# A change to a kernel

A Trainium2 kernel in raw Bass. Each change is traced through the code before it is run; then its result is given, and at the end why.

## The inputs

From the reference program:

~~~python
kernel_name = 'mk_gnn_resnorm_d1_gnn_r8_658456'
_drawn_inputs = setup_inputs
def setup_inputs(seed: int=0):
    np.random.seed(seed)
    _w = jnp.asarray
    def _rec_inputs():
        import jax
        import jax.numpy as jnp
        _gk = jax.random.key(seed)
        x = -0.0005121 + 1.001 * jax.random.normal(jax.random.fold_in(_gk, 1), (12500, 64), jnp.float32)
        src = jax.random.randint(jax.random.fold_in(_gk, 2), (400000,), 0, 12500, jnp.int32)
        dst = jnp.minimum((12500 * jax.random.uniform(jax.random.fold_in(_gk, 3), (400000,)) ** 2.0).astype(jnp.int32), 99999)
        _o = jnp.argsort(dst, stable=True)
        src = src[_o]
        dst = dst[_o]
        edge_attr_64 = -9.77346e-05 + 0.999888 * jax.random.normal(jax.random.fold_in(_gk, 12), (400000, 64), jnp.float32)
        return (x, src, dst, edge_attr_64)
    x, src, dst, edge_attr_64 = _rec_inputs()
    def _L0_gnn_setup():
        import jax, jax.numpy as jnp
        import numpy as np
        N_NODES = 6250
        N_EDGES = 100000
        NDIM_IN = 64
        EDIM = 64
        NDIM_OUT = 64
        key = jax.random.key(seed)
        ks = jax.random.split(key, 8)
        def xav(k, shape):
            fan_in, fan_out = (shape[0], shape[-1])
            std = np.sqrt(2.0) * np.sqrt(2.0 / (fan_in + fan_out))
            return jax.random.normal(k, shape, dtype=jnp.float32) * std
        return {'nfeats': jax.random.normal(ks[0], (N_NODES, NDIM_IN), dtype=jnp.float32), 'efeats': jax.random.normal(ks[1], (N_EDGES, EDIM), dtype=jnp.float32), 'W_ne': xav(ks[2], (NDIM_IN + EDIM, NDIM_OUT)), 'W_attn': xav(ks[3], (2 * NDIM_IN + EDIM, 1)), 'b_attn': jnp.zeros((1,), dtype=jnp.float32), 'W_out': xav(ks[4], (NDIM_IN + NDIM_OUT, NDIM_OUT)), 'src': jax.random.randint(ks[5], (N_EDGES,), 0, N_NODES, dtype=jnp.int64 if jax.config.jax_enable_x64 else jnp.int32), 'dst': jax.random.randint(ks[6], (N_EDGES,), 0, N_NODES, dtype=jnp.int64 if jax.config.jax_enable_x64 else jnp.int32)}
    _L0_gnn_all = _L0_gnn_setup()
    _L0_gnn_in = {k: v for k, v in _L0_gnn_all.items() if k in ('W_ne', 'W_attn', 'b_attn', 'W_out')}
    del _L0_gnn_all
    return {'x': x, 'src': src, 'dst': dst, 'edge_attr_64': edge_attr_64, 'L0_gnn_W_ne': _L0_gnn_in['W_ne'], 'L0_gnn_W_attn': _L0_gnn_in['W_attn'], 'L0_gnn_b_attn': _L0_gnn_in['b_attn'], 'L0_gnn_W_out': _L0_gnn_in['W_out']}
def setup_inputs(seed=0):
    import zlib
    import numpy as np
    out = dict(_drawn_inputs(seed))
    spreads = {}
    factors = {}
    for name, (base, spread) in spreads.items():
        noise = np.random.default_rng([zlib.crc32(name.encode()), seed]).standard_normal(out[name].shape)
        drawn = base * np.exp(spread * noise) if base else spread * noise
        out[name] = jnp.asarray(drawn.astype(out[name].dtype))
    for name, factor in factors.items():
        out[name] = (out[name] * factor).astype(out[name].dtype)
    return out
~~~

## The kernel

This version passes the check below. Parts that the changes do not touch are left out, as marked.

~~~python
from contextlib import ExitStack
import concourse.bass as bass
from concourse import mybir
F32 = mybir.dt.float32
I32 = mybir.dt.int32
U32 = mybir.dt.uint32
ALU = mybir.AluOpType
ACT = mybir.ActivationFunctionType
AX = mybir.AxisListType.X
AXY = mybir.AxisListType.XY
P = 128
J = 8
ST = P * J
RING = 10
LAG = 3
BEHIND = 2
AHEAD = 3
F = 64
XW = F + 1
EF_AT = 528
ONE_PAST = EF_AT + 8 * F
SLOT = 1056
AW = 2 * XW
SLOPE = 0.01
EPS = 1e-5
FAR = 2.0 ** 48
UNSEEN = 1e24
KEEP = 1e30
TINY = 1e-30
CB = 14
def graph_attention(nc, x, src, dst, ef, w_ne, w_att, b_att, w_out, out):
    N, E = x.shape[0], src.shape[0]
    NB = -(-N // P)
    NL = N - (NB - 1) * P
    NT = -(-E // ST)
    PL = (E - (NT - 1) * ST) // J
    TURNS = (NT - 1) // RING
    PAIRS = NB // 2
    YT = YS = 7
    TC = -(-NT // P)
    OCT = NB // 8
    NR = NB - 8 * OCT
# ... lines 43 to 47 left out
    with ctx:
        def sb(name, shape, dt=F32):
            return ctx.enter_context(nc.sbuf_tensor(name, shape, dt))
        def ps(name, shape, dt=F32):
            return ctx.enter_context(nc.psum_tensor(name, shape, dt))
        def sem(name):
            return ctx.enter_context(nc.semaphore(name))
        bounds_i = nc.dram_tensor("bounds_i", (TC * P, 2), I32, kind="Internal").ap()
        bounds_f = nc.dram_tensor("bounds_f", (TC * P, 2), F32, kind="Internal").ap()
        scores = nc.dram_tensor("scores", (2, ST), F32, kind="Internal").ap()
        ident = sb("ident", [P, P])
# ... lines 59 to 63 left out
        ba = sb("ba", [P, 1])
# ... lines 65 to 74 left out
        acc = sb("acc", [P, (NB + 1) * AW])
        accv = acc[:, :].rearrange("p (b f) -> p b f", f=AW)
        accz = acc[:, :].rearrange("p (b k w) -> p b k w", k=2, w=XW)
        node = sb("node", [P, NB + 1, 3])
        V = sb("V", [P, RING * SLOT + (J - 1) * XW + 2 * (EF_AT - J + 1) - SLOT])
        Vs = V[:, 0:RING * SLOT].rearrange("p (s w) -> p s w", w=SLOT)
        Vx = Vs[:, :, 0:J * XW].rearrange("p s (j w) -> p s j w", w=XW)
# ... lines 82 to 89 left out
        half = sb("half", [P, NT, 2])
# ... lines 91 to 96 left out
        u = sb("u", [P, 2, J])
        um = sb("um", [P, ST])
        e1 = sb("e1", [P, ST])
        zb = sb("zb", [P, ST])
        zT = dbc[:, :, :].bitcast(F32)
        pT = sb("pT", [P, 2, 512])
        nbias = sb("nbias", [P, 1])
        wnode = sb("wnode", [P, 3])
        slopes = sb("slopes", [P, 3])
        bounds = sb("bounds", [P, 3])
        cmax = sb("cmax", [P, 1])
        nn = sb("nn", [P, 1])
        ebias = sb("ebias", [P, 3])
        alpha = sb("alpha", [P, LAG + 1, 2])
        rl = sb("rl", [P, NB])
        mean = sb("mean", [P, 8])
        var = sb("var", [P, NB])
        rstd = sb("rstd", [P, NB])
        raw = acc[:, :].bitcast(I32)
        dst_t = raw[:, 0:TC * ST].rearrange("p (c e) -> p c e", c=TC)
        psE = ps("psE", [P, ST])
        psS = ps("psS", [P, ST])
        psT = ps("psT", [P, 2, 512])
        psG = ps("psG", [P, 512])
        psM = ps("psM", [P, 512])
        wa_v = psM[:, 0:2 * F].rearrange("p (k f) -> p k f", f=F)
# ... lines 123 to 136 left out
        lowf_in = sem("lowf_in")
# ... lines 138 to 152 left out
        y_ready = sem("y_ready")
        y_copied = sem("y_copied")
        v_free = [sem(f"v_free{s}") for s in range(RING)]
        sq_done = sem("sq_done")
        e_done = sem("e_done")
        mx_done = sem("mx_done")
        tr = [sem("tr0"), sem("tr1")]
        pt = [sem("pt0"), sem("pt1")]
        agg_half = sem("agg_half")
        agg_done = sem("agg_done")
        pt_clear = sem("pt_clear")
        merged = sem("merged")
        node_set = sem("node_set")
        wn0 = sem("wn0")
        wn1 = sem("wn1")
        prod_done = sem("prod_done")
        cmax_done = sem("cmax_done")
        nbias_done = sem("nbias_done")
        bounds_done = sem("bounds_done")
        nn_done = sem("nn_done")
        ebias_done = sem("ebias_done")
        scaled = sem("scaled")
        u_done = sem("u_done")
        all_merged = sem("all_merged")
# ... lines 177 to 180 left out
        o_read = sem("o_read")
# ... lines 182 to 190 left out
        def width(o):
            return 8 if not isinstance(o, int) or 0 <= o < OCT else NR if o == OCT else 0
        def octets(engine, octet, late):
            for o in range(4):
                octet(o, o % 2)
            with engine.Fori(2, OCT // 2) if OCT > 4 else ExitStack() as i:
                if OCT > 4:
                    octet(2 * i, 0)
                    octet(2 * i + 1, 1)
            for o in range(max(4, OCT), OCT + 1 + late):
                octet(o, o % 2)
        block = ctx.enter_context(nc.Block())
        def edge_rows(dram, t):
            return dram[bass.ds(t * ST, ST)] if not isinstance(t, int) else dram[t * ST:(t + 1) * ST]
# ... lines 205 to 207 left out
            def load_src(t, s):
                sp.dma_start(srcs[:, s, :], edge_rows(src, t).rearrange("(p j) -> p j", j=J).bitcast(U32)).then_inc(idx_in[s], 16)
            def load_ef(t, s):
                sp.dma_start(Ve[:, s, :, :], (ef[bass.ds(t * ST, ST), :]).rearrange("(p j) f -> p j f", j=J)).then_inc(ef_in[s], 16)
            def load_dst(t, r):
                sp.dma_start(dbc[:, r, :], edge_rows(dst, t).rearrange("(a e) -> a e", a=1).broadcast_to((P, ST))).then_inc(d_in[r], 16)
            def store_scores(n, r):
                sp.wait_ge(u_done, n + 1)
                sp.dma_start(scores[r, :].rearrange("(p j) -> p j", j=J), u[:, r, :]).then_inc(u_out, 16)
            def spread_scores(n, r):
                sp.wait_ge(u_out, 16 * n + 16)
                sp.dma_start(ubc[:, r, :], scores[r:r + 1, :].broadcast_to((P, ST))).then_inc(u_in[r], 16)
# ... lines 220 to 251 left out
            def step(k, s):
                t, n, r = RING * k + s, RING * k + (s - RING + LAG + 2), (s + LAG) % 2
                store_scores(n, r)
                load_dst(n, r)
                spread_scores(n, r)
                if not isinstance(k, int) or s + AHEAD < RING:
                    ahead = (s + AHEAD) % RING
                    sp.wait_ge(h_in[ahead], 16 * J * (k + (1 if s + AHEAD >= RING else 0)))
                    load_src(t + AHEAD, ahead)
                sp.wait_ge(v_free[s], k + (1 if s >= RING - BEHIND else 0))
                load_ef(t, s)
# ... lines 263 to 298 left out
        def _(pool):
# ... lines 300 to 308 left out
            def gather(s, n):
                for j in range(J):
                    nc.gpsimd.indirect_dma_start(Vx[0:n, s, j, 0:F], None, x[:, :],
                                                 bass.IndirectOffsetOnAxis(ap=srcs[0:n, s, j:j + 1], axis=0)).then_inc(h_in[s], 16)
# ... lines 313 to 331 left out
            def octet(o, par):
                w = width(o)
                pool.wait_ge(z_turned, 2 * o + 2)
                nc.gpsimd.tensor_tensor((e1, zb)[par][:, 0:w * P].rearrange("p (b k f) -> p b k f", k=2, f=F), accz[:, bass.ds(8 * o, w), :, 0:F],
                                        rl[:, bass.ds(8 * o, w)].unsqueeze(2).unsqueeze(3).broadcast_to((P, w, 2, F)), ALU.mult).then_inc(z_ready, 1)
            octets(pool, octet, 0)
        @block.scalar
        def _(act):
# ... lines 340 to 365 left out
            def y_pair(n):
                act.wait_ge(y_ready, n + 2)
                nc.scalar.copy(xsT[:, :], xT_y)
                nc.scalar.copy(y1[:, bass.ds(2 * n, 2), :].rearrange("p b f -> p (b f)"), y_out).then_inc(y_copied, 1)
            def x_pair(n):
                nc.scalar.copy(xs[:, :], xt[:, bass.ds(2 * n, 2), :].rearrange("p b f -> p (b f)")).then_inc(xs_ready, 1)
# ... lines 372 to 376 left out
            block_of = [act.alloc_register(f"b_{i}_before_act") for i in range(LAG + 1)]
            slots = [act.alloc_register(f"alpha_slot{i}_act") for i in range(LAG + 1)]
            spare = act.alloc_register("alpha_slot_spare_act")
            act.reg_mov(g, 1)
            for i in range(LAG + 1):
                act.reg_mov(slots[i], i)
                act.reg_mov(block_of[i], 0)
            def weights_out(G, i):
                act.wait_ge(tr[i], G + i)
                act.wait_ge((agg_half, agg_done)[i], G + i)
                nc.scalar.copy(pT[:, i, :], psT[:, i, :]).then_inc(pt[i], 1)
            def rescale(G):
                bb = act.snap(block_of[LAG - 1], min_val=0, max_val=NB - 1)
                sl = act.snap(slots[LAG - 1], min_val=0, max_val=LAG)
                act.wait_ge(lowf_in, 16)
                act.wait_ge(merged, G + 1)
                for i in range(2):
                    row = accv[:, bass.ds(bb + i, 1), :].rearrange("p a f -> p (a f)")
                    last = nc.scalar.mul(row, row, alpha[:, bass.ds(sl, 1), i])
                last.then_inc(scaled, 1)
            def pass_on():
                act.reg_mov(spare, act.snap(slots[LAG]))
                for i in range(LAG, 0, -1):
                    act.reg_mov(block_of[i], act.snap(block_of[i - 1]))
                    act.reg_mov(slots[i], act.snap(slots[i - 1]))
                act.reg_mov(slots[0], act.snap(spare))
                act.reg_add(g, g, 1)
            def supertile(k, s, ahead):
                t = RING * k + s
                act.reg_mov(low_block, act.snap(coming[0]))
                act.reg_mov(count, act.snap(coming[1]))
                first = act.snap(low_block, min_val=0, max_val=NB - 1)
                windows = act.snap(count, min_val=1, max_val=NB)
                if ahead:
                    act.wait_ge(d_in[s % 2], 16 * (RING // 2 * k + s // 2) + 16)
                else:
                    act.wait_ge(d_in[s % 2], 16 * (t // 2) + 32)
                with act.Fori(0, windows) as w:
                    G = act.snap(g)
                    act.reg_mov(block_of[0], first + w)
                    act.wait_ge(lowf_in, 16)
                    nc.scalar.activation(nbias[:, :], nidbias[:, bass.ds(t, 1)], ACT.Identity, bias=wshift[:, bass.ds(w, 1)]).then_inc(nbias_done, 1)
                    act.wait_ge(nbias_done, G)
                    nc.scalar.activation(psS[:, :], dbc[:, s % 2, :], ACT.Square, bias=nbias[:, 0:1], scale=FAR).then_inc(sq_done, 1)
                    rescale(G)
                    act.wait_ge(nn_done, G)
                    nc.scalar.activation(ebias[:, :], wnode[:, :], ACT.Identity, bias=nn[:, 0:1], scale=-1.0).then_inc(ebias_done, 1)
                    act.wait_ge(lowf_in, 16)
                    act.wait_ge(ebias_done, G)
                    nc.scalar.activation(alpha[:, bass.ds(act.snap(slots[0], min_val=0, max_val=LAG), 1), :].rearrange("p a k -> p (a k)"),
                                         half[:, bass.ds(t, 1), :].rearrange("p a k -> p (a k)"), ACT.Exp, scale=ebias[:, 2:3])
                    nc.scalar.activation(psE[:, :], um[:, :], ACT.Exp, bias=ebias[:, 1:2], scale=SLOPE)
                    nc.scalar.activation(zb[:, :], um[:, :], ACT.Exp, bias=ebias[:, 0:1]).then_inc(e_done, 1)
                    weights_out(G, 0)
                    weights_out(G, 1)
                    pass_on()
                if ahead:
                    act.load(coming, trip[0:1, bass.ds(2 * t + 2, 2)])
# ... lines 435 to 456 left out
            def octet(o, par):
                w, w1, w3 = width(o), width(o - 1), width(o - 3)
                if w3:
                    blk3 = bass.ds(8 * (o - 3), w3)
                    act.wait_ge(var_done, o - 2)
                    nc.scalar.activation(rstd[:, blk3], var[:, blk3], ACT.Sqrt).then_inc(std_ready, 1)
                for i in range(-(-w // 4)):
                    m = min(4, w - 4 * i)
                    act.wait_ge(z_turned, 2 * o + i + 5)
                    if i == 0:
                        act.wait_ge(o_ready, o + 1)
                    nc.scalar.copy(zT[:, par, 512 * i:512 * i + m * P], psT[:, i, 0:m * P]).then_inc(z_copied, 1)
                if w1:
                    act.wait_ge(cen_done, o)
                    nc.scalar.activation(ubc[:, 1 - par, 0:w1 * F].rearrange("p (b f) -> p b f", f=F), y0[:, bass.ds(8 * (o - 1), w1), :],
                                         ACT.Square).then_inc(sq_ready, 1)
            octets(act, octet, 3)
        @block.vector
        def _(dve):
            steps = [0]
            def step(ins):
                steps[0] += 1
                ins.then_inc(dve_step, 1)
                dve.wait_ge(dve_step, steps[0])
# ... lines 481 to 484 left out
            nc.vector.memset(Vs[:, :, ONE_PAST:ONE_PAST + 1], 0.0)
            nc.vector.memset(node[:, :, 2:3], UNSEEN)
            nc.vector.memset(node[:, NB:NB + 1, 0:2], 0.0)
            nc.vector.memset(alpha[:, :, :], 1.0)
            nc.vector.memset(slopes[:, 0:1], -1.0)
            nc.vector.memset(slopes[:, 1:2], -SLOPE)
            nc.vector.memset(slopes[:, 2:3], 0.0)
# ... lines 492 to 495 left out
            def dot(b, n, w, dest):
                step(nc.vector.tensor_tensor(prod[:, 0:n * F].rearrange("p (b f) -> p b f", f=F), xt[:, b:b + n, 0:F],
                                             wa[:, w * F:(w + 1) * F].unsqueeze(1).broadcast_to((P, n, F)), ALU.mult))
                return nc.vector.tensor_reduce(dest, prod[:, 0:n * F].rearrange("p (b f) -> p b f", f=F), AX, ALU.add)
# ... lines 500 to 519 left out
                if b + n == NB:
                    dve.wait_ge(xr_in, 16)
                step(dot(b, n, 1, node[:, b:b + n, 0]))
            step(nc.vector.tensor_scalar(node[:, 0:NB, 0], node[:, 0:NB, 0], ba[:, 0:1], -1.0, ALU.add, ALU.mult))
            step(nc.vector.tensor_scalar(node[:, 0:NB, 1], node[:, 0:NB, 0], SLOPE, None, ALU.mult))
            def edge_product(s):
                for k, rows in enumerate((Vx[:, s, :, 0:F], Ve[:, s, :, :])):
                    last = nc.vector.tensor_tensor(prod[:, k * J * F:(k + 1) * J * F].rearrange("p (j f) -> p j f", f=F), rows,
                                                   wa_v[:, k:k + 1, :].broadcast_to((P, J, F)), ALU.mult)
                return last
            def edge_score(i):
                return nc.vector.tensor_reduce(u[:, i, :], prod[:, :].rearrange("p (k j f) -> p j k f", k=2, f=F), AXY, ALU.add)
# ... lines 532 to 548 left out
            step(nc.vector.tensor_scalar(keep[:, :, :], half[:, :, :], -KEEP, KEEP, ALU.mult, ALU.add))
            dve.wait_ge(wz_copied, 1)
            nc.vector.memset(psG[:, :], 0.0).then_inc(agg_done, 1)
            nc.vector.memset(pT[:, :, :], 0.0).then_inc(pt_clear, 1)
            nc.vector.memset(psE[:, :], 0.0)
            step(nc.vector.memset(zb[:, :], 0.0))
            nc.vector.memset(psT[:, 1, :], 0.0).then_inc(tr[1], 1)
            dve.sem_inc(e_done, 1)
            dve.sem_inc(scaled, 1)
            dve.sem_inc(merged, 1)
            dve.wait_ge(acc_cleared, 2)
            dve.sem_inc(node_set, 1)
            dve.wait_ge(trip_in, 16)
# ... lines 562 to 573 left out
            def merge(G):
                tb = dve.snap(tile_of[LAG], min_val=0, max_val=NT - 1)
                bb = dve.snap(block_of[LAG], min_val=0, max_val=NB - 1)
                dve.wait_ge(scaled, G)
                dve.wait_ge(agg_done, G)
                for i in range(2):
                    row = accv[:, bass.ds(bb + i, 1), :].rearrange("p a f -> p (a f)")
                    last = nc.vector.scalar_tensor_tensor(row, psG[:, 0:AW], half[:, bass.ds(tb, 1), i], row, ALU.mult, ALU.add)
                last.then_inc(merged, 1)
            def weigh(G):
                dve.wait_ge(e_done, G)
                dve.wait_ge(tr[1], G)
                nc.vector.tensor_tensor(e1[:, :], zb[:, :], psE[:, :], ALU.max).then_inc(mx_done, 1)
            def pass_on():
                for i in range(LAG, 0, -1):
                    dve.reg_mov(tile_of[i], dve.snap(tile_of[i - 1]))
                    dve.reg_mov(block_of[i], dve.snap(block_of[i - 1]))
                dve.reg_add(g, g, 1)
            def supertile(k, s, left, y_steps=None):
                t = RING * k + s
                s2, k2 = (s + 2) % RING, k + (s + 2) // RING
                r = s % 2
                dve.reg_mov(low_block, dve.snap(coming[0]))
                dve.reg_mov(count, dve.snap(coming[1]))
                first = dve.snap(low_block, min_val=0, max_val=NB - 1)
                windows = dve.snap(count, min_val=1, max_val=NB)
                dve.reg_mov(tile_of[0], t)
                scored = 16 * (RING // 2 * k + s // 2) + 16
                with dve.Fori(0, windows) as w:
                    G = dve.snap(g)
                    dve.reg_mov(bn, first + w)
                    b = dve.snap(bn, min_val=0, max_val=NB - 1)
                    dve.reg_mov(block_of[0], b)
                    ts = bass.ds(t, 1)
                    dve.wait_ge(node_set, G)
                    dve.wait_ge(u_in[r], scored)
                    dve.wait_ge(e_done, G)
                    nc.vector.tensor_scalar(wnode[:, :], node[:, bass.ds(b, 1), :].rearrange("p a k -> p (a k)"), half[:, ts, 0], None, ALU.mult).then_inc(wn0, 1)
                    weigh(G)
                    dve.wait_ge(wn0, G)
                    nc.vector.scalar_tensor_tensor(wnode[:, :], node[:, bass.ds(b + 1, 1), :].rearrange("p a k -> p (a k)"), half[:, ts, 1], wnode[:, :],
                                                   ALU.mult, ALU.add).then_inc(wn1, 1)
                    merge(G)
                    dve.wait_ge(lowf_in, 16)
                    dve.wait_ge(mx_done, G)
                    dve.wait_ge(sq_done, G)
                    nc.vector.tensor_tensor_reduce(out=um[:, :], in0=ubc[:, r, :], in1=psS[:, :], scale=1.0, scalar=-3e38,
                                                   op0=ALU.subtract, op1=ALU.max, accum_out=cmax[:, :]).then_inc(cmax_done, 1)
                    dve.wait_ge(cmax_done, G)
                    dve.wait_ge(wn1, G)
                    nc.vector.scalar_tensor_tensor(bounds[:, :], slopes[:, :], cmax[:, 0:1], wnode[:, :], ALU.mult, ALU.add).then_inc(bounds_done, 1)
                    dve.wait_ge(bounds_done, G)
                    nc.vector.tensor_reduce(nn[:, :], bounds[:, :], AX, ALU.min).then_inc(nn_done, 1)
                    dve.wait_ge(nn_done, G)
                    nc.vector.scalar_tensor_tensor(node[:, bass.ds(b, 2), 2], keep[:, ts, :].rearrange("p a k -> p (a k)"), nn[:, 0:1], node[:, bass.ds(b, 2), 2],
                                                   ALU.add, ALU.min).then_inc(node_set, 1)
                    pass_on()
                if left >= 1:
                    dve.load(coming, trip[0:1, bass.ds(2 * t + 2, 2)])
                if left >= 2:
                    dve.wait_ge(ef_in[s2], 16 * k2 + 16)
                    dve.wait_ge(h_in[s2], 16 * J * k2 + 16 * J)
                    if y_steps is not None:
                        dve.wait_ge(y_ready, y_steps + 1)
                    edge_product(s2).then_inc(prod_done, 1)
                    dve.wait_ge(u_out, 16 * t + 16)
                    dve.wait_ge(prod_done, t + 1)
                    edge_score(r).then_inc(u_done, 1)
                    dve.wait_ge(u_done, t + 3)
            with dve.Fori(0, YT) as k:
                for s in range(RING):
                    supertile(k, s, RING, YS * k + min(s, YS))
            dve.wait_ge(y_ready, PAIRS + 2)
            with dve.Fori(YT, TURNS - 1) as k:
                for s in range(RING):
                    supertile(k, s, RING)
            for s in range(RING):
                supertile(TURNS - 1, s, RING - s)
            supertile(TURNS, 0, 0)
            for i in range(LAG):
                if i == 0:
                    weigh(dve.snap(g))
                merge(dve.snap(g))
                pass_on()
            dve.wait_ge(merged, dve.snap(g))
            step(nc.vector.tensor_scalar(rl[:, :], accv[:, 0:NB, F], TINY, None, ALU.max))
            nc.vector.reciprocal(rl[:, :], rl[:, :]).then_inc(all_merged, 1)
            dve.sem_inc(o_read, 2)
            dve.wait_ge(y_copied, PAIRS + 2)
            def octet(o, par):
                w, w1, w2 = width(o), width(o - 1), width(o - 2)
                if w:
                    rows = y0[:, bass.ds(8 * o, w), :]
                    prodv = prod[:, 0:w * F].rearrange("p (b f) -> p b f", f=F)
                    dve.wait_ge(o_ready, o + 3)
                    nc.vector.tensor_tensor(rows, rows, psE[:, par * 512:par * 512 + w * F].rearrange("p (b f) -> p b f", f=F), ALU.add).then_inc(o_read, 1)
                if w1:
                    blk1 = bass.ds(8 * (o - 1), w1)
                    dve.wait_ge(sq_ready, o)
                    nc.vector.tensor_reduce(var[:, blk1], ubc[:, 1 - par, 0:w1 * F].rearrange("p (b f) -> p b f", f=F), AX, ALU.add).then_inc(sq_summed, 1)
                if w:
                    dve.wait_ge(o_read, o + 3)
                    nc.vector.scalar_tensor_tensor(prodv, rows, 0.0, xt[:, bass.ds(8 * o, w), 0:F], ALU.max, ALU.add).then_inc(relu_done, 1)
                if w1:
                    dve.wait_ge(sq_summed, o)
                    nc.vector.tensor_scalar(var[:, blk1], var[:, blk1], 1.0 / F, EPS, ALU.mult, ALU.add).then_inc(var_done, 1)
                if w:
                    dve.wait_ge(relu_done, o + 1)
                    nc.vector.tensor_reduce(mean[:, 0:w], prodv, AX, ALU.add).then_inc(sum_done, 1)
                if w2:
                    blk2 = bass.ds(8 * (o - 2), w2)
                    dve.wait_ge(std_ready, o - 1)
                    nc.vector.reciprocal(rstd[:, blk2], rstd[:, blk2]).then_inc(rstd_done, 1)
                if w:
                    dve.wait_ge(sum_done, o + 1)
                    nc.vector.scalar_tensor_tensor(rows, mean[:, 0:w].unsqueeze(2).broadcast_to((P, w, F)), -1.0 / F, prodv, ALU.mult, ALU.add).then_inc(cen_done, 1)
                if w2:
                    dve.wait_ge(rstd_done, o - 1)
                    nc.vector.tensor_tensor(y0[:, blk2, :], y0[:, blk2, :], rstd[:, blk2].unsqueeze(2).broadcast_to((P, w2, F)), ALU.mult).then_inc(rows_ready, 1)
            octets(dve, octet, 2)
        @block.tensor
        def _(pe):
# ... lines 696 to 700 left out
            def y_turn():
                nc.tensor.transpose(xT_y, xs[:, :], ident[:, :])
            def y_multiply():
                return nc.tensor.matmul(y_out, xsT[:, :], wo_xx[:, :], start=True, stop=True)
            def y_pair(n):
                pe.wait_ge(xs_ready, n + 1)
                pe.wait_ge(y_copied, n + 1)
                y_turn()
                y_multiply().then_inc(y_ready, 1)
            g = pe.alloc_register("g_pe")
            coming = pe.alloc_register("coming_pe")
            count = pe.alloc_register("count_pe")
            slot = [pe.alloc_register(f"slot_{i}_before") for i in range(LAG)]
            for i in range(LAG):
                pe.reg_mov(slot[i], 0)
            pe.reg_mov(g, 1)
            pe.wait_ge(pt_clear, 1)
            pe.sem_inc(pt[0], 1)
            pe.sem_inc(pt[1], 1)
            pe.sem_inc(y_ready, 1)
            def turn(i):
                for j in range(4):
                    last = nc.tensor.transpose(psT[:, i, j * P:(j + 1) * P], e1[:, :].rearrange("q (p j) -> q j p", j=J)[:, 4 * i + j, :], ident[:, :])
                last.then_inc(tr[i], 1)
            def multiply(i, sv):
                for j in range(4):
                    last = nc.tensor.matmul(psG[:, 0:AW], pT[:, i, j * P:(j + 1) * P],
                                            V[:, bass.ds(sv + XW * (4 * i + j), 2 * (EF_AT - 4 * i - j))].rearrange("p (k w) -> p k w", k=2)[:, :, 0:XW],
                                            start=(i == 0 and j == 0), stop=(i == 1 and j == 3))
                last.then_inc((agg_half, agg_done)[i], 1)
            def window(turns):
                G = pe.snap(g)
                sv = pe.snap(slot[2], min_val=0, max_val=(RING - 1) * SLOT)
                pe.wait_ge(pt[0], G)
                pe.wait_ge(pt[1], G)
                if turns:
                    pe.wait_ge(mx_done, G)
                    turn(0)
                    turn(1)
                pe.wait_ge(merged, G + 1)
                multiply(0, sv)
                multiply(1, sv)
            def pass_on():
                for i in range(LAG - 1, 0, -1):
                    pe.reg_mov(slot[i], pe.snap(slot[i - 1]))
                pe.reg_add(g, g, 1)
            def supertile(t, s, ahead):
                pe.reg_mov(count, pe.snap(coming))
                windows = pe.snap(count, min_val=1, max_val=NB)
                pe.reg_mov(slot[0], s * SLOT)
                with pe.Fori(0, windows):
                    window(True)
                    pass_on()
                if ahead:
                    pe.load(coming, trip[0:1, bass.ds(2 * t + 3, 1)])
                    pe.wait_ge(agg_done, pe.snap(g))
                    pe.sem_inc(v_free[(s - BEHIND) % RING], 1)
            pe.wait_ge(trip_in, 16)
            pe.load(coming, trip[0:1, 1:2])
            with pe.Fori(0, YT) as k:
# ... lines 761 to 769 left out
                for s in range(RING):
                    supertile(RING * k + s, s, True)
            supertile(NT - 1, 0, False)
            window(True)
            pass_on()
            window(False)
            pe.sem_inc(z_turned, 4)
            pe.sem_inc(o_ready, 2)
            def octet(o, par):
                w, w1 = width(o), width(o - 1)
                if w:
                    pe.wait_ge(z_ready, o + 1)
                for i in range(-(-w // 4)):
                    pe.wait_ge(z_copied, 2 * o + i + 1)
                    m = min(4, w - 4 * i)
                    for j in range(m):
                        last = nc.tensor.transpose(psT[:, i, j * P:(j + 1) * P], (e1, zb)[par][:, (4 * i + j) * P:(4 * i + j + 1) * P], ident[:, :])
                    last.then_inc(z_turned, 1)
                if w1:
                    pe.wait_ge(o_read, o)
                    for i in range(-(-w1 // 4)):
                        pe.wait_ge(z_copied, 2 * o + i + 1)
                        for j in range(4 * i, min(w1, 4 * i + 4)):
                            last = nc.tensor.matmul(psE[:, (1 - par) * 512 + j * F:(1 - par) * 512 + (j + 1) * F], zT[:, 1 - par, j * P:(j + 1) * P],
                                                    wz[:, :], start=True, stop=True)
                    last.then_inc(o_ready, 1)
            octets(pe, octet, 1)
_INS = ['x', 'src', 'dst', 'edge_attr_64', 'L0_gnn_W_ne', 'L0_gnn_W_attn', 'L0_gnn_b_attn', 'L0_gnn_W_out']
_OUTS = [((12500, 64), 'float32')]
def kernel(**inputs):
# ... lines 800 to 805 left out
    for name in _INS:
        a = _np.ascontiguousarray(inputs[name])
        arrays[f"in_{name}_dram"] = a
        args.append(nc.dram_tensor(f"in_{name}_dram", a.shape, _mybir.dt.from_np(a.dtype), kind="ExternalInput").ap())
    for i, (shape, dtype) in enumerate(_OUTS):
        dt = _mybir.dt.from_np(_np.dtype(dtype))
        args.append(nc.dram_tensor(f"out_{i}_dram", shape, dt, kind="ExternalOutput").ap())
# ... lines 813 to 816 left out
~~~

## The check

Each version is built for the chip and then run in the instruction-level simulator with its race detector on. The run must end, and the outputs must be finite and agree with the reference within bounds. A version can fail by a data race, a semaphore race, a deadlock, NaN or inf, wrong values, a read of memory that it has not written, or a refusal by the build. The simulator fills memory that was never written with NaN and refuses most reads of bytes that still belong to an earlier tile.

## Change 1, to the kernel above

~~~diff
--- before.py
+++ after.py
@@ -13,7 +13,7 @@
 ST = P * J
 RING = 10
 LAG = 3
-BEHIND = 2
+BEHIND = 3
 AHEAD = 3
 F = 64
 XW = F + 1
@@ -75,7 +75,7 @@
         acc = sb("acc", [P, (NB + 1) * AW])
         accv = acc[:, :].rearrange("p (b f) -> p b f", f=AW)
         accz = acc[:, :].rearrange("p (b k w) -> p b k w", k=2, w=XW)
-        node = sb("node", [P, NB + 1, 3])
+        node = sb("node", [P, NB + 1, 5])
         V = sb("V", [P, RING * SLOT + (J - 1) * XW + 2 * (EF_AT - J + 1) - SLOT])
         Vs = V[:, 0:RING * SLOT].rearrange("p (s w) -> p s w", w=SLOT)
         Vx = Vs[:, :, 0:J * XW].rearrange("p s (j w) -> p s j w", w=XW)
@@ -97,16 +97,15 @@
         u = sb("u", [P, 2, J])
         um = sb("um", [P, ST])
         e1 = sb("e1", [P, ST])
-        zb = sb("zb", [P, ST])
         zT = dbc[:, :, :].bitcast(F32)
         pT = sb("pT", [P, 2, 512])
         nbias = sb("nbias", [P, 1])
-        wnode = sb("wnode", [P, 3])
+        wnode = sb("wnode", [P, 5])
         slopes = sb("slopes", [P, 3])
         bounds = sb("bounds", [P, 3])
         cmax = sb("cmax", [P, 1])
         nn = sb("nn", [P, 1])
-        ebias = sb("ebias", [P, 3])
+        dif = sb("dif", [P, 1])
         alpha = sb("alpha", [P, LAG + 1, 2])
         rl = sb("rl", [P, NB])
         mean = sb("mean", [P, 8])
@@ -114,9 +113,8 @@
         rstd = sb("rstd", [P, NB])
         raw = acc[:, :].bitcast(I32)
         dst_t = raw[:, 0:TC * ST].rearrange("p (c e) -> p c e", c=TC)
-        psE = ps("psE", [P, ST])
         psS = ps("psS", [P, ST])
-        psT = ps("psT", [P, 2, 512])
+        psT = ps("psT", [P, 4, 512])
         psG = ps("psG", [P, 512])
         psM = ps("psM", [P, 512])
         wa_v = psM[:, 0:2 * F].rearrange("p (k f) -> p k f", f=F)
@@ -155,12 +153,12 @@
         v_free = [sem(f"v_free{s}") for s in range(RING)]
         sq_done = sem("sq_done")
         e_done = sem("e_done")
-        mx_done = sem("mx_done")
+        low_done = sem("low_done")
+        lr_done = sem("lr_done")
         tr = [sem("tr0"), sem("tr1")]
         pt = [sem("pt0"), sem("pt1")]
         agg_half = sem("agg_half")
         agg_done = sem("agg_done")
-        pt_clear = sem("pt_clear")
         merged = sem("merged")
         node_set = sem("node_set")
         wn0 = sem("wn0")
@@ -170,7 +168,7 @@
         nbias_done = sem("nbias_done")
         bounds_done = sem("bounds_done")
         nn_done = sem("nn_done")
-        ebias_done = sem("ebias_done")
+        dif_done = sem("dif_done")
         scaled = sem("scaled")
         u_done = sem("u_done")
         all_merged = sem("all_merged")
@@ -332,7 +330,7 @@
             def octet(o, par):
                 w = width(o)
                 pool.wait_ge(z_turned, 2 * o + 2)
-                nc.gpsimd.tensor_tensor((e1, zb)[par][:, 0:w * P].rearrange("p (b k f) -> p b k f", k=2, f=F), accz[:, bass.ds(8 * o, w), :, 0:F],
+                nc.gpsimd.tensor_tensor((e1, um)[par][:, 0:w * P].rearrange("p (b k f) -> p b k f", k=2, f=F), accz[:, bass.ds(8 * o, w), :, 0:F],
                                         rl[:, bass.ds(8 * o, w)].unsqueeze(2).unsqueeze(3).broadcast_to((P, w, 2, F)), ALU.mult).then_inc(z_ready, 1)
             octets(pool, octet, 0)
         @block.scalar
@@ -377,19 +375,23 @@
             block_of = [act.alloc_register(f"b_{i}_before_act") for i in range(LAG + 1)]
             slots = [act.alloc_register(f"alpha_slot{i}_act") for i in range(LAG + 1)]
             spare = act.alloc_register("alpha_slot_spare_act")
+            banks = [act.alloc_register("banks_act"), act.alloc_register("banks_before_act")]
+            act.reg_mov(banks[0], 0)
+            act.reg_mov(banks[1], 2)
             act.reg_mov(g, 1)
             for i in range(LAG + 1):
                 act.reg_mov(slots[i], i)
                 act.reg_mov(block_of[i], 0)
             def weights_out(G, i):
-                act.wait_ge(tr[i], G + i)
-                act.wait_ge((agg_half, agg_done)[i], G + i)
-                nc.scalar.copy(pT[:, i, :], psT[:, i, :]).then_inc(pt[i], 1)
+                turned = act.snap(banks[1], min_val=0, max_val=2)
+                act.wait_ge(tr[i], G)
+                act.wait_ge((agg_half, agg_done)[i], G + 1)
+                nc.scalar.copy(pT[:, i, :], psT[:, bass.ds(turned + i, 1), :].rearrange("p a e -> p (a e)")).then_inc(pt[i], 1)
             def rescale(G):
                 bb = act.snap(block_of[LAG - 1], min_val=0, max_val=NB - 1)
                 sl = act.snap(slots[LAG - 1], min_val=0, max_val=LAG)
                 act.wait_ge(lowf_in, 16)
-                act.wait_ge(merged, G + 1)
+                act.wait_ge(merged, G)
                 for i in range(2):
                     row = accv[:, bass.ds(bb + i, 1), :].rearrange("p a f -> p (a f)")
                     last = nc.scalar.mul(row, row, alpha[:, bass.ds(sl, 1), i])
@@ -400,11 +402,13 @@
                     act.reg_mov(block_of[i], act.snap(block_of[i - 1]))
                     act.reg_mov(slots[i], act.snap(slots[i - 1]))
                 act.reg_mov(slots[0], act.snap(spare))
+                act.reg_mov(banks[1], act.snap(banks[0]))
                 act.reg_add(g, g, 1)
             def supertile(k, s, ahead):
                 t = RING * k + s
                 act.reg_mov(low_block, act.snap(coming[0]))
                 act.reg_mov(count, act.snap(coming[1]))
+                act.reg_mov(banks[0], 2 * (s % 2))
                 first = act.snap(low_block, min_val=0, max_val=NB - 1)
                 windows = act.snap(count, min_val=1, max_val=NB)
                 if ahead:
@@ -418,15 +422,20 @@
                     nc.scalar.activation(nbias[:, :], nidbias[:, bass.ds(t, 1)], ACT.Identity, bias=wshift[:, bass.ds(w, 1)]).then_inc(nbias_done, 1)
                     act.wait_ge(nbias_done, G)
                     nc.scalar.activation(psS[:, :], dbc[:, s % 2, :], ACT.Square, bias=nbias[:, 0:1], scale=FAR).then_inc(sq_done, 1)
+                    act.wait_ge(wn1, G)
+                    act.wait_ge(cmax_done, G)
+                    nc.scalar.activation(psS[:, :], um[:, :], ACT.Identity, bias=wnode[:, 4:5], scale=SLOPE).then_inc(low_done, 1)
+                    act.wait_ge(nn_done, G)
+                    nc.scalar.activation(dif[:, :], wnode[:, 2:3], ACT.Identity, bias=nn[:, 0:1], scale=-1.0).then_inc(dif_done, 1)
+                    act.wait_ge(lowf_in, 16)
+                    act.wait_ge(dif_done, G + 1)
+                    nc.scalar.activation(alpha[:, bass.ds(act.snap(slots[0], min_val=0, max_val=LAG), 1), :].rearrange("p a k -> p (a k)"),
+                                         half[:, bass.ds(t, 1), :].rearrange("p a k -> p (a k)"), ACT.Exp, scale=dif[:, 0:1])
                     rescale(G)
-                    act.wait_ge(nn_done, G)
-                    nc.scalar.activation(ebias[:, :], wnode[:, :], ACT.Identity, bias=nn[:, 0:1], scale=-1.0).then_inc(ebias_done, 1)
-                    act.wait_ge(lowf_in, 16)
-                    act.wait_ge(ebias_done, G)
-                    nc.scalar.activation(alpha[:, bass.ds(act.snap(slots[0], min_val=0, max_val=LAG), 1), :].rearrange("p a k -> p (a k)"),
-                                         half[:, bass.ds(t, 1), :].rearrange("p a k -> p (a k)"), ACT.Exp, scale=ebias[:, 2:3])
-                    nc.scalar.activation(psE[:, :], um[:, :], ACT.Exp, bias=ebias[:, 1:2], scale=SLOPE)
-                    nc.scalar.activation(zb[:, :], um[:, :], ACT.Exp, bias=ebias[:, 0:1]).then_inc(e_done, 1)
+                    act.wait_ge(tr[0], G)
+                    act.wait_ge(tr[1], G)
+                    act.wait_ge(lr_done, G + 1)
+                    nc.scalar.activation(e1[:, :], um[:, :], ACT.Exp, bias=nn[:, 0:1]).then_inc(e_done, 1)
                     weights_out(G, 0)
                     weights_out(G, 1)
                     pass_on()
@@ -485,6 +494,7 @@
             nc.vector.memset(Vs[:, :, ONE_PAST:ONE_PAST + 1], 0.0)
             nc.vector.memset(node[:, :, 2:3], UNSEEN)
             nc.vector.memset(node[:, NB:NB + 1, 0:2], 0.0)
+            nc.vector.memset(node[:, NB:NB + 1, 3:5], 0.0)
             nc.vector.memset(alpha[:, :, :], 1.0)
             nc.vector.memset(slopes[:, 0:1], -1.0)
             nc.vector.memset(slopes[:, 1:2], -SLOPE)
@@ -520,8 +530,10 @@
                 if b + n == NB:
                     dve.wait_ge(xr_in, 16)
                 step(dot(b, n, 1, node[:, b:b + n, 0]))
-            step(nc.vector.tensor_scalar(node[:, 0:NB, 0], node[:, 0:NB, 0], ba[:, 0:1], -1.0, ALU.add, ALU.mult))
+            step(nc.vector.tensor_scalar(node[:, 0:NB, 3], node[:, 0:NB, 0], ba[:, 0:1], None, ALU.add))
+            step(nc.vector.tensor_scalar(node[:, 0:NB, 0], node[:, 0:NB, 3], -1.0, None, ALU.mult))
             step(nc.vector.tensor_scalar(node[:, 0:NB, 1], node[:, 0:NB, 0], SLOPE, None, ALU.mult))
+            step(nc.vector.tensor_scalar(node[:, 0:NB, 4], node[:, 0:NB, 3], SLOPE, None, ALU.mult))
             def edge_product(s):
                 for k, rows in enumerate((Vx[:, s, :, 0:F], Ve[:, s, :, :])):
                     last = nc.vector.tensor_tensor(prod[:, k * J * F:(k + 1) * J * F].rearrange("p (j f) -> p j f", f=F), rows,
@@ -549,13 +561,15 @@
             step(nc.vector.tensor_scalar(keep[:, :, :], half[:, :, :], -KEEP, KEEP, ALU.mult, ALU.add))
             dve.wait_ge(wz_copied, 1)
             nc.vector.memset(psG[:, :], 0.0).then_inc(agg_done, 1)
-            nc.vector.memset(pT[:, :, :], 0.0).then_inc(pt_clear, 1)
-            nc.vector.memset(psE[:, :], 0.0)
-            step(nc.vector.memset(zb[:, :], 0.0))
-            nc.vector.memset(psT[:, 1, :], 0.0).then_inc(tr[1], 1)
+            for i in range(2):
+                nc.vector.memset(psT[:, i:4:2, :], 0.0).then_inc(tr[i], 1)
+            dve.wait_ge(agg_done, 1)
+            dve.sem_inc(agg_done, 1)
+            dve.sem_inc(agg_half, 2)
             dve.sem_inc(e_done, 1)
+            dve.sem_inc(dif_done, 1)
+            dve.sem_inc(lr_done, 1)
             dve.sem_inc(scaled, 1)
-            dve.sem_inc(merged, 1)
             dve.wait_ge(acc_cleared, 2)
             dve.sem_inc(node_set, 1)
             dve.wait_ge(trip_in, 16)
@@ -580,10 +594,6 @@
                     row = accv[:, bass.ds(bb + i, 1), :].rearrange("p a f -> p (a f)")
                     last = nc.vector.scalar_tensor_tensor(row, psG[:, 0:AW], half[:, bass.ds(tb, 1), i], row, ALU.mult, ALU.add)
                 last.then_inc(merged, 1)
-            def weigh(G):
-                dve.wait_ge(e_done, G)
-                dve.wait_ge(tr[1], G)
-                nc.vector.tensor_tensor(e1[:, :], zb[:, :], psE[:, :], ALU.max).then_inc(mx_done, 1)
             def pass_on():
                 for i in range(LAG, 0, -1):
                     dve.reg_mov(tile_of[i], dve.snap(tile_of[i - 1]))
@@ -597,6 +607,9 @@
                 dve.reg_mov(count, dve.snap(coming[1]))
                 first = dve.snap(low_block, min_val=0, max_val=NB - 1)
                 windows = dve.snap(count, min_val=1, max_val=NB)
+                if left >= 1:
+                    dve.wait_ge(agg_done, dve.snap(g))
+                    dve.sem_inc(v_free[(s - BEHIND) % RING], 1)
                 dve.reg_mov(tile_of[0], t)
                 scored = 16 * (RING // 2 * k + s // 2) + 16
                 with dve.Fori(0, windows) as w:
@@ -605,28 +618,30 @@
                     b = dve.snap(bn, min_val=0, max_val=NB - 1)
                     dve.reg_mov(block_of[0], b)
                     ts = bass.ds(t, 1)
+                    merge(G)
                     dve.wait_ge(node_set, G)
                     dve.wait_ge(u_in[r], scored)
-                    dve.wait_ge(e_done, G)
+                    dve.wait_ge(dif_done, G)
+                    dve.wait_ge(lr_done, G)
                     nc.vector.tensor_scalar(wnode[:, :], node[:, bass.ds(b, 1), :].rearrange("p a k -> p (a k)"), half[:, ts, 0], None, ALU.mult).then_inc(wn0, 1)
-                    weigh(G)
                     dve.wait_ge(wn0, G)
                     nc.vector.scalar_tensor_tensor(wnode[:, :], node[:, bass.ds(b + 1, 1), :].rearrange("p a k -> p (a k)"), half[:, ts, 1], wnode[:, :],
                                                    ALU.mult, ALU.add).then_inc(wn1, 1)
-                    merge(G)
                     dve.wait_ge(lowf_in, 16)
-                    dve.wait_ge(mx_done, G)
+                    dve.wait_ge(e_done, G)
                     dve.wait_ge(sq_done, G)
                     nc.vector.tensor_tensor_reduce(out=um[:, :], in0=ubc[:, r, :], in1=psS[:, :], scale=1.0, scalar=-3e38,
                                                    op0=ALU.subtract, op1=ALU.max, accum_out=cmax[:, :]).then_inc(cmax_done, 1)
                     dve.wait_ge(cmax_done, G)
                     dve.wait_ge(wn1, G)
-                    nc.vector.scalar_tensor_tensor(bounds[:, :], slopes[:, :], cmax[:, 0:1], wnode[:, :], ALU.mult, ALU.add).then_inc(bounds_done, 1)
+                    nc.vector.scalar_tensor_tensor(bounds[:, :], slopes[:, :], cmax[:, 0:1], wnode[:, 0:3], ALU.mult, ALU.add).then_inc(bounds_done, 1)
                     dve.wait_ge(bounds_done, G)
                     nc.vector.tensor_reduce(nn[:, :], bounds[:, :], AX, ALU.min).then_inc(nn_done, 1)
                     dve.wait_ge(nn_done, G)
                     nc.vector.scalar_tensor_tensor(node[:, bass.ds(b, 2), 2], keep[:, ts, :].rearrange("p a k -> p (a k)"), nn[:, 0:1], node[:, bass.ds(b, 2), 2],
                                                    ALU.add, ALU.min).then_inc(node_set, 1)
+                    dve.wait_ge(low_done, G)
+                    nc.vector.scalar_tensor_tensor(um[:, :], um[:, :], wnode[:, 3:4], psS[:, :], ALU.add, ALU.max).then_inc(lr_done, 1)
                     pass_on()
                 if left >= 1:
                     dve.load(coming, trip[0:1, bass.ds(2 * t + 2, 2)])
@@ -643,19 +658,16 @@
             with dve.Fori(0, YT) as k:
                 for s in range(RING):
                     supertile(k, s, RING, YS * k + min(s, YS))
-            dve.wait_ge(y_ready, PAIRS + 2)
             with dve.Fori(YT, TURNS - 1) as k:
                 for s in range(RING):
-                    supertile(k, s, RING)
+                    supertile(k, s, RING, PAIRS + 1)
             for s in range(RING):
-                supertile(TURNS - 1, s, RING - s)
+                supertile(TURNS - 1, s, RING - s, PAIRS + 1)
             supertile(TURNS, 0, 0)
             for i in range(LAG):
-                if i == 0:
-                    weigh(dve.snap(g))
                 merge(dve.snap(g))
                 pass_on()
-            dve.wait_ge(merged, dve.snap(g))
+            dve.wait_ge(merged, dve.snap(g) - 1)
             step(nc.vector.tensor_scalar(rl[:, :], accv[:, 0:NB, F], TINY, None, ALU.max))
             nc.vector.reciprocal(rl[:, :], rl[:, :]).then_inc(all_merged, 1)
             dve.sem_inc(o_read, 2)
@@ -666,7 +678,7 @@
                     rows = y0[:, bass.ds(8 * o, w), :]
                     prodv = prod[:, 0:w * F].rearrange("p (b f) -> p b f", f=F)
                     dve.wait_ge(o_ready, o + 3)
-                    nc.vector.tensor_tensor(rows, rows, psE[:, par * 512:par * 512 + w * F].rearrange("p (b f) -> p b f", f=F), ALU.add).then_inc(o_read, 1)
+                    nc.vector.tensor_tensor(rows, rows, psS[:, par * 512:par * 512 + w * F].rearrange("p (b f) -> p b f", f=F), ALU.add).then_inc(o_read, 1)
                 if w1:
                     blk1 = bass.ds(8 * (o - 1), w1)
                     dve.wait_ge(sq_ready, o)
@@ -710,17 +722,18 @@
             g = pe.alloc_register("g_pe")
             coming = pe.alloc_register("coming_pe")
             count = pe.alloc_register("count_pe")
-            slot = [pe.alloc_register(f"slot_{i}_before") for i in range(LAG)]
-            for i in range(LAG):
+            slot = [pe.alloc_register(f"slot_{i}_before") for i in range(2)]
+            for i in range(2):
                 pe.reg_mov(slot[i], 0)
             pe.reg_mov(g, 1)
-            pe.wait_ge(pt_clear, 1)
+            room = pe.alloc_register("room_pe")
             pe.sem_inc(pt[0], 1)
             pe.sem_inc(pt[1], 1)
             pe.sem_inc(y_ready, 1)
-            def turn(i):
+            def turn(i, r):
                 for j in range(4):
-                    last = nc.tensor.transpose(psT[:, i, j * P:(j + 1) * P], e1[:, :].rearrange("q (p j) -> q j p", j=J)[:, 4 * i + j, :], ident[:, :])
+                    last = nc.tensor.transpose(psT[:, 2 * r + i, j * P:(j + 1) * P],
+                                               e1[:, :].rearrange("q (p j) -> q j p", j=J)[:, 4 * i + j, :], ident[:, :])
                 last.then_inc(tr[i], 1)
             def multiply(i, sv):
                 for j in range(4):
@@ -728,33 +741,35 @@
                                             V[:, bass.ds(sv + XW * (4 * i + j), 2 * (EF_AT - 4 * i - j))].rearrange("p (k w) -> p k w", k=2)[:, :, 0:XW],
                                             start=(i == 0 and j == 0), stop=(i == 1 and j == 3))
                 last.then_inc((agg_half, agg_done)[i], 1)
-            def window(turns):
+            def window(turns, r=0):
                 G = pe.snap(g)
-                sv = pe.snap(slot[2], min_val=0, max_val=(RING - 1) * SLOT)
-                pe.wait_ge(pt[0], G)
-                pe.wait_ge(pt[1], G)
+                sv = pe.snap(slot[1], min_val=0, max_val=(RING - 1) * SLOT)
                 if turns:
-                    pe.wait_ge(mx_done, G)
-                    turn(0)
-                    turn(1)
+                    free = pe.snap(room)
+                    pe.wait_ge(pt[0], free)
+                    pe.wait_ge(pt[1], free)
+                    pe.wait_ge(e_done, G + 1)
+                    turn(0, r)
+                    turn(1, r)
                 pe.wait_ge(merged, G + 1)
-                multiply(0, sv)
-                multiply(1, sv)
+                for i in range(2):
+                    pe.wait_ge(pt[i], G + 1)
+                    multiply(i, sv)
             def pass_on():
-                for i in range(LAG - 1, 0, -1):
+                for i in range(1, 0, -1):
                     pe.reg_mov(slot[i], pe.snap(slot[i - 1]))
                 pe.reg_add(g, g, 1)
+                pe.reg_add(room, g, 1)
             def supertile(t, s, ahead):
                 pe.reg_mov(count, pe.snap(coming))
                 windows = pe.snap(count, min_val=1, max_val=NB)
                 pe.reg_mov(slot[0], s * SLOT)
+                pe.reg_mov(room, pe.snap(g))
                 with pe.Fori(0, windows):
-                    window(True)
+                    window(True, s % 2)
                     pass_on()
                 if ahead:
                     pe.load(coming, trip[0:1, bass.ds(2 * t + 3, 1)])
-                    pe.wait_ge(agg_done, pe.snap(g))
-                    pe.sem_inc(v_free[(s - BEHIND) % RING], 1)
             pe.wait_ge(trip_in, 16)
             pe.load(coming, trip[0:1, 1:2])
             with pe.Fori(0, YT) as k:
@@ -770,8 +785,6 @@
                 for s in range(RING):
                     supertile(RING * k + s, s, True)
             supertile(NT - 1, 0, False)
-            window(True)
-            pass_on()
             window(False)
             pe.sem_inc(z_turned, 4)
             pe.sem_inc(o_ready, 2)
@@ -783,14 +796,14 @@
                     pe.wait_ge(z_copied, 2 * o + i + 1)
                     m = min(4, w - 4 * i)
                     for j in range(m):
-                        last = nc.tensor.transpose(psT[:, i, j * P:(j + 1) * P], (e1, zb)[par][:, (4 * i + j) * P:(4 * i + j + 1) * P], ident[:, :])
+                        last = nc.tensor.transpose(psT[:, i, j * P:(j + 1) * P], (e1, um)[par][:, (4 * i + j) * P:(4 * i + j + 1) * P], ident[:, :])
                     last.then_inc(z_turned, 1)
                 if w1:
                     pe.wait_ge(o_read, o)
                     for i in range(-(-w1 // 4)):
                         pe.wait_ge(z_copied, 2 * o + i + 1)
                         for j in range(4 * i, min(w1, 4 * i + 4)):
-                            last = nc.tensor.matmul(psE[:, (1 - par) * 512 + j * F:(1 - par) * 512 + (j + 1) * F], zT[:, 1 - par, j * P:(j + 1) * P],
+                            last = nc.tensor.matmul(psS[:, (1 - par) * 512 + j * F:(1 - par) * 512 + (j + 1) * F], zT[:, 1 - par, j * P:(j + 1) * P],
                                                     wz[:, :], start=True, stop=True)
                     last.then_inc(o_ready, 1)
             octets(pe, octet, 1)
~~~

### Trace

1. The hunks in order.
- `BEHIND` 2 to 3: the `v_free` slot index and the SP wait count.
- `node`, `wnode` 3 to 5 columns; `zb`, `ebias` dropped, `dif` added.
- `psE` dropped, `psT` 2 to 4 banks.
- Semaphores: `mx_done`, `pt_clear`, `ebias_done` out; `low_done`, `lr_done`, `dif_done` in.
- Pool octet: `zb` becomes `um`.
- ACT: `banks` registers, new `weights_out` waits, `rescale` waits `merged >= G`, window body rewritten (`psS`, `dif`, `alpha`, `e1`).
- DVE setup: `node` columns 3 and 4, `psT` memsets, new starting counts; `dve.sem_inc(merged, 1)` removed.
- DVE window: `weigh` removed, `v_free` release moved here, `merge(G)` first, new `um` instruction, `y_steps` waits, final wait `g - 1`; octet reads `psS`.
- PE: two `slot` registers, `room`, `turn(i, r)`, reordered `window`, one tail window removed, octet on `um` and `psS`.

2. PSUM space. Before: `psE` 2, `psS` 2, `psT` 2, `psG` 1, `psM` 1 banks. After: `psS` 2, `psT` 4, `psG` 1, `psM` 1, again 8 banks. Each transpose writes 128 fp32 columns inside bank `2*r+i`. It fits.

3. Starting counts. Old: `agg_done` 1, `agg_half` 0, `tr[1]` 1, `e_done` 1, `scaled` 1, `merged` 1, `node_set` 1, `pt` 1 each. New: `agg_done` 2, `agg_half` 2, `tr` 1 each, `e_done`, `dif_done`, `lr_done`, `scaled`, `node_set` 1, `pt` 1 each, `merged` 0. The setup lines of ACT and PE are partly left out; the diff shows no change there.

4. Counting `merged`. Its only printed increment is `last.then_inc(merged, 1)` in `merge`. In the old code it started at 1 and stood at G+1 after `merge(G)`. That matches the old `rescale` wait `G + 1`, the PE wait `G + 1` and the final `dve.wait_ge(merged, dve.snap(g))`, so no hidden increment existed. Now it stands at G after `merge(G)`. ACT's `rescale(G)` waits `merged >= G`, that is `merge(G)`; the final wait `g - 1` is the last merge. Both were adapted. PE keeps `pe.wait_ge(merged, G + 1)`, which now means `merge(G+1)`.

5. Can `merge(G+1)` finish before PE's `multiply` of window G? It waits `scaled >= G+1` and `agg_done >= G+1`. `agg_done` is 2 at the start and G+2 after the multiplies of window G, so G+1 is met by the multiplies of window G-1. `scaled` is G+1 after `rescale(G)`, which needs only `merge(G)`. Trip G=1: PE waits `merged >= 2`; `merge(2)` needs `agg_done >= 2` (preset) and `rescale(1)`. No cycle on these lines; the shifted wait is a moved pipeline stage.

6. Which data does `merge(G)` take? PE window G multiplies `pT` copied in ACT's `weights_out(G)`, from `banks[1]`, the banks turned in window G-1, with `slot[1]`, the slot of window G-1. So multiply G yields window G-1's sums. `merge(G)` waits `agg_done >= G`, multiply G-2, window G-3's sums, matching `tile_of[LAG]` with LAG 3. Multiply G-1 overwrites `psG` only after `merged >= G`, which is `merge(G)`. `psG` alternates strictly. Trip 1 copies banks 2,3, zeroed by the memsets that increment `tr[i]`; `act.wait_ge(tr[i], 1)` covers them. `merge(1)`, `merge(2)` read zeroed `psG`; the wait `agg_done >= 1` follows the memset.

7. Deadlock around DVE code between windows. Between window G and `merge(G+1)` DVE waits on `low_done`, `ef_in`, `h_in`, `y_ready`, `u_out`, then `agg_done >= g` with g = G+1, multiply G-1. PE multiply G now depends on DVE passing these. `y_ready` comes from PE's `y_pair`, placed in the left-out lines of the PE loop. After the last window of supertile s of turn k, DVE waits `y_ready >= 7k + min(s,7) + 1`. At k=0, s=0 that is 1, PE's preset. At s=1 it is 2, the first `y_pair`; PE must issue it before finishing supertile 1's last multiply. If it stands after supertile 0 this holds: PE finishes supertile 0 once DVE reaches the first merge of supertile 1, which needed only 1. At k=1, s=0 the count is 8, seven pairs, all from turn 0. The later wait `PAIRS + 2` = 51 moved from before supertile 70 to after its windows, which allows for PE finishing supertile 69 only after `merge` in supertile 70. The placement lines are left out, so this is not closed from print.

8. `v_free`. At the start of supertile t DVE waits multiply g-1, which reads the slot of window g-2, and so multiply g-2 and g-1 are done. Window g-1 lies in tile t-1, window g-2 in t-1 or t-2; slot t-3 is read only by earlier multiplies, and matmuls complete in program order by the Trainium skill, TensorE page. SP for tile t waits for the release at supertile t-7; DVE needs `ef_in` of t+2 after supertile t, released at t-5. The total of increments is 390 as before. Slots 7, 8, 9 get the `+1` in SP's wait. `load_src` ahead has its own `h_in` wait; the pool's gather waits are left out.

9. `psS` in a window. Square(G) writes it; DVE's reduce reads after `sq_done >= G`; ACT's Identity overwrites after `cmax_done >= G`; DVE reads after `low_done >= G`; Square(G+1) follows ACT's wait `lr_done >= G+1`, the count after that read. Identity against Square on ACT is ordered through `sq_done` and `cmax_done`.

10. `um`, `e1`, `nn`. DVE's in-place `um` write waits for `low_done`, ACT's read of `um`. Exp waits `lr_done >= G+1`. The next reduce waits `e_done >= G+1`, the count after Exp(G), which also guards `nn` and covers the earlier `alpha` activation only by queue order. Exp writes `e1` after `tr >= G`, the turns of window G-1. PE turns after `e_done >= G+1`.

11. `wnode`, `dif`. DVE rewrites `wnode` in window G+1 after `dif_done >= G+1` and `lr_done >= G+1`, which cover `dif`, Identity and its own read. `dif(G+1)` overwrites what `alpha(G)` read: it waits `nn_done >= G+1`, which follows `e_done >= G+1`, an increment issued after `alpha(G)`. The old `ebias` chain had this form too, but the cover here is that later increment. `rescale(G)` reads slot `slots[2]`, written two windows before, with own-engine waits between.

12. `psT` banks. `pt` is G+1 after `weights_out(G)`. Within a supertile `room` = G+1 for later windows: the same banks were turned in G-1 and copied in `weights_out(G)`, so PE waits for it. That copy needs `tr >= G` and `agg >= G+1`, multiply G-1, both earlier. First window: `room` = G, other parity, last copied at or before `weights_out(G-1)`. The final supertile 390 has r=0, tile 389 r=1. `pT` overwrite waits multiply G-1.

13. Values. max(um+d, SLOPE·um+SLOPE·d) then exp(· + nn) equals the old max of two exponentials; `dif` equals old `ebias[:, 2]`. Masked `um` stays finite and gives 0. The new DVE instruction has one PSUM input.

14. Tail, W windows. PE `window(False)` at G=W+1 waits `merged >= W+2` and `pt >= W+2`; `merge(W+2)` needs `scaled >= W+2`, `merge(W+3)` needs `agg_done >= W+3` and `scaled >= W+3`. ACT's tail is left out and unchanged: it must call `rescale` twice and `weights_out(W+1)`. Whether it does more copies or in what order is not printed. The old code needed the same two rescales. A further `weights_out(W+2)` would wait `tr >= W+2`, never reached; old PE's last window needed `pt >= W+2` only, one tail copy. The octet's `um` write by the pool follows `all_merged`-type waits, left out.

15. Weighing. No printed line shows a fault. The open points are the unseen ACT tail and `y_pair` placement, where a deadlock is possible. The riskiest new access is the transpose into `psT` banks still being copied, closed by `pe.wait_ge(pt[0], free)` with `room`. The version is expected to pass.

Verdict before the run: it passes the check (chance of passing: 62 in 100).

### Result

The version passed the check. It also gave the right result on a Trainium2 chip.

## Why change 1 passed

A near version failed with a data race:

~~~text
RaceCondition: Single-core race (core 0)
WRITE(wnode) without proper synchronization with prior op READ(wnode) which is DVE instruction #5137, but this WRITE is only synchronized with DVE instructions through #5136.
[cut]
~~~

From that version to this one:

~~~diff
--- before.py
+++ after.py
@@ -435,5 +435,5 @@
                     act.wait_ge(tr[0], G)
                     act.wait_ge(tr[1], G)
-                    act.wait_ge(lr_done, G)
+                    act.wait_ge(lr_done, G + 1)
                     nc.scalar.activation(e1[:, :], um[:, :], ACT.Exp, bias=nn[:, 0:1]).then_inc(e_done, 1)
                     weights_out(G, 0)
@@ -569,4 +569,5 @@
             dve.sem_inc(e_done, 1)
             dve.sem_inc(dif_done, 1)
+            dve.sem_inc(lr_done, 1)
             dve.sem_inc(scaled, 1)
             dve.wait_ge(acc_cleared, 2)
@@ -622,4 +623,5 @@
                     dve.wait_ge(u_in[r], scored)
                     dve.wait_ge(dif_done, G)
+                    dve.wait_ge(lr_done, G)
                     nc.vector.tensor_scalar(wnode[:, :], node[:, bass.ds(b, 1), :].rearrange("p a k -> p (a k)"), half[:, ts, 0], None, ALU.mult).then_inc(wn0, 1)
                     dve.wait_ge(wn0, G)
~~~

The weak place is the new last Vector instruction of the window, `scalar_tensor_tensor(um, um, wnode[:, 3:4], psS, ...).then_inc(lr_done, 1)`. It reads `wnode` as a per-partition scalar, and the next window's `tensor_scalar(wnode[:, :], ...)` overwrites it on the same engine. The rule behind the message: a write must be ordered after the prior read by a wait or an explicit drain, and queue order on DVE does not count.

In the near version, where no edge product stands between the two windows, the waits before that write were `scaled` and `agg_done` in `merge(G)`, then `node_set`, `u_in[r]` and `dif_done`; none of them follows the previous window's `um` instruction. `node_set` is raised by the instruction just before the `um` one, which fits "synchronized ... through #5136" with the read at #5137; the `um` instruction is the only DVE read of `wnode` after it.

`dve.wait_ge(lr_done, G)` closes it. With the preset `dve.sem_inc(lr_done, 1)`, the count reaches G once window G-1's `um` instruction completes, and window 1 passes on the preset. The preset shifts ACT's count, hence `act.wait_ge(lr_done, G + 1)`.

The old kernel's last DVE read of `wnode` was the `bounds` instruction, covered by `dve.wait_ge(bounds_done, G)`. The Trainium skill, VectorE page, measures stale same-engine reads after writes; it does not measure a write after a read, so harm on a chip from the near version is not run.

The trace in hindsight. The forecast was right. Step 11 closed the near version's fault: `lr_done >= G+1` covers DVE's own read. Step 15 ranked the `psT` transposes as riskiest instead.

Step 5 is false at "`scaled` ... needs only `merge(G)`": `rescale(G)` now also stands behind the waits on `wn1`, `cmax_done`, `nn_done` and `dif_done`; none depends on multiply G, so no cycle. Step 8 is false at "multiply g-1, which reads the slot of window g-2": `agg_done >= g` is met by multiply g-2, which reads the slot of window g-3, and the last window of tile t-3 is g-3 at the latest (when tiles t-2 and t-1 have one window each); the release holds without margin.

Steps 7 and 14 rested on left-out lines (`y_pair` placement, ACT's tail); the pass settles both deadlock doubts.

To carry over. When a change adds a new last reader of a small buffer in a raw Bass loop, check that a wait before the next trip's write covers that reader (by its own increment, or by that of a later compute instruction of its engine, as in step 11), also on the same engine. A preset of one added for the first trip shifts by one every other wait after it on that semaphore that is still to name the same instruction.
